# Second-norm transposed rows routed through a DRAM ring, with the early and half of the late split copies moved to GpSimd

A Trainium2 kernel in raw Bass, reviewed for correctness before it was run.

## The reference

~~~python
import numpy as np
import jax
import jax.numpy as jnp
def _softmax(x, axis=-1):
    return jax.nn.softmax(x, axis=axis)
def _gelu(x):
    return jax.nn.gelu(x, approximate=True)
def _silu(x):
    return jax.nn.silu(x)
def _sigmoid(x):
    return jax.nn.sigmoid(x)
def _layernorm(x, axis=-1, eps=1e-5):
    m = jnp.mean(x, axis=axis, keepdims=True)
    v = jnp.var(x, axis=axis, keepdims=True)
    return (x - m) / jnp.sqrt(v + eps)
def _scatter_add(tgt, idx, src, axis=0):
    return tgt.at[idx].add(src)
def _segment_sum(src, seg, n):
    return jax.ops.segment_sum(src, seg, n)
kernel_name = 'mk_conv_seq_d1_conv_nhwc96_23ea7d'
def setup_inputs(seed: int = 0):
    np.random.seed(seed)
    _w = jnp.asarray
    def _rec_inputs():
        import jax
        import jax.numpy as jnp
        _gk = jax.random.key(seed)
        x = -0.0002221 + 1 * jax.random.normal(jax.random.fold_in(_gk, 1), (4, 256, 256, 96), jnp.float32)
        return x
    x = _rec_inputs()
    def _L0_conv_setup():
        import jax, jax.numpy as jnp
        import numpy as np
        EMBED = 96
        HEADS = 3
        KD = EMBED // HEADS
        WIN = 8
        SHIFT = 4
        EPS = 1e-06
        def _ln(x, g, b):
            m = jnp.mean(x, axis=-1, keepdims=True)
            v = jnp.mean(jnp.square(x - m), axis=-1, keepdims=True)
            return (x - m) * jax.lax.rsqrt(v + EPS) * g + b
        key = jax.random.key(seed)
        ks = jax.random.split(key, 8)
        d = EMBED
        s = 0.02
        def rn(k, shape):
            return jax.random.normal(k, shape, jnp.float32) * s
        return {'x': jax.random.normal(ks[0], (4, 256, 256, d), jnp.float32), 'ln1_g': jnp.ones((d,), jnp.float32), 'ln1_b': jnp.zeros((d,), jnp.float32), 'wq': rn(ks[1], (d, HEADS, KD)), 'bq': jnp.zeros((HEADS, KD), jnp.float32), 'wk': rn(ks[2], (d, HEADS, KD)), 'bk': jnp.zeros((HEADS, KD), jnp.float32), 'wv': rn(ks[3], (d, HEADS, KD)), 'bv': jnp.zeros((HEADS, KD), jnp.float32), 'wo': rn(ks[4], (HEADS, KD, d)), 'bo': jnp.zeros((d,), jnp.float32), 'ln2_g': jnp.ones((d,), jnp.float32), 'ln2_b': jnp.zeros((d,), jnp.float32), 'w1': rn(ks[5], (d, 4 * d)), 'b1': jnp.zeros((4 * d,), jnp.float32), 'w2': rn(ks[6], (4 * d, d)), 'b2': jnp.zeros((d,), jnp.float32)}
    _L0_conv_all = _L0_conv_setup()
    _L0_conv_in = {k: v for k, v in _L0_conv_all.items() if k in ('ln1_g', 'ln1_b', 'wq', 'bq', 'wk', 'bk', 'wv', 'bv', 'wo', 'bo', 'ln2_g', 'ln2_b', 'w1', 'b1', 'w2', 'b2', )}
    del _L0_conv_all
    return {
        "x": x,
        "L0_conv_ln1_g": _L0_conv_in["ln1_g"],
        "L0_conv_ln1_b": _L0_conv_in["ln1_b"],
        "L0_conv_wq": _L0_conv_in["wq"],
        "L0_conv_bq": _L0_conv_in["bq"],
        "L0_conv_wk": _L0_conv_in["wk"],
        "L0_conv_bk": _L0_conv_in["bk"],
        "L0_conv_wv": _L0_conv_in["wv"],
        "L0_conv_bv": _L0_conv_in["bv"],
        "L0_conv_wo": _L0_conv_in["wo"],
        "L0_conv_bo": _L0_conv_in["bo"],
        "L0_conv_ln2_g": _L0_conv_in["ln2_g"],
        "L0_conv_ln2_b": _L0_conv_in["ln2_b"],
        "L0_conv_w1": _L0_conv_in["w1"],
        "L0_conv_b1": _L0_conv_in["b1"],
        "L0_conv_w2": _L0_conv_in["w2"],
        "L0_conv_b2": _L0_conv_in["b2"],
    }
def reference(x, L0_conv_ln1_g, L0_conv_ln1_b, L0_conv_wq, L0_conv_bq, L0_conv_wk, L0_conv_bk, L0_conv_wv, L0_conv_bv, L0_conv_wo, L0_conv_bo, L0_conv_ln2_g, L0_conv_ln2_b, L0_conv_w1, L0_conv_b1, L0_conv_w2, L0_conv_b2):
    import jax
    import jax.numpy as jnp
    def _L0_conv_ref(x, ln1_g, ln1_b, wq, bq, wk, bk, wv, bv, wo, bo, ln2_g, ln2_b, w1, b1, w2, b2):
        import jax, jax.numpy as jnp
        import numpy as np
        EMBED = 96
        HEADS = 3
        KD = EMBED // HEADS
        WIN = 8
        SHIFT = 4
        EPS = 1e-06
        def _ln(x, g, b):
            m = jnp.mean(x, axis=-1, keepdims=True)
            v = jnp.mean(jnp.square(x - m), axis=-1, keepdims=True)
            return (x - m) * jax.lax.rsqrt(v + EPS) * g + b
        B, H, W, C = x.shape
        xs = jnp.roll(x, shift=(-SHIFT, -SHIFT), axis=(1, 2))
        win = xs.reshape(B, H // WIN, WIN, W // WIN, WIN, C)
        win = win.transpose(0, 1, 3, 2, 4, 5).reshape(-1, WIN * WIN, C)
        h = _ln(win, ln1_g, ln1_b)
        q = jnp.einsum('ntc,chd->nthd', h, wq) + bq
        k = jnp.einsum('ntc,chd->nthd', h, wk) + bk
        v = jnp.einsum('ntc,chd->nthd', h, wv) + bv
        scores = jnp.einsum('nqhd,nkhd->nhqk', q, k) * (1.0 / np.sqrt(KD))
        attn = jax.nn.softmax(scores, axis=-1)
        o = jnp.einsum('nhqk,nkhd->nqhd', attn, v)
        attn_out = jnp.einsum('nqhd,hdc->nqc', o, wo) + bo
        win = win + attn_out
        h2 = _ln(win, ln2_g, ln2_b)
        mlp = jax.nn.gelu(h2 @ w1 + b1, approximate=False) @ w2 + b2
        win = win + mlp
        x2 = win.reshape(B, H // WIN, W // WIN, WIN, WIN, C)
        x2 = x2.transpose(0, 1, 3, 2, 4, 5).reshape(B, H, W, C)
        return jnp.roll(x2, shift=(SHIFT, SHIFT), axis=(1, 2))
    def _gn(v, G=32, eps=1e-5):
        B_, H_, W_, C_ = v.shape
        g = v.reshape(B_, H_, W_, G, C_ // G)
        m = jnp.mean(g, axis=(1, 2, 4), keepdims=True)
        s = jnp.var(g, axis=(1, 2, 4), keepdims=True)
        return ((g - m) / jnp.sqrt(s + eps)).reshape(v.shape)
    def _ln_c(v, eps=1e-6):
        m = jnp.mean(v, axis=-1, keepdims=True)
        s = jnp.var(v, axis=-1, keepdims=True)
        return (v - m) / jnp.sqrt(s + eps)
    def _ln_t(v, eps=1e-5):
        m = jnp.mean(v, axis=-1, keepdims=True)
        s = jnp.var(v, axis=-1, keepdims=True)
        return (v - m) / jnp.sqrt(s + eps)
    def _to_tokens(v):
        B_, H_, W_, C_ = v.shape
        return v.reshape(B_, H_ * W_, C_)
    def _from_tokens(t, like):
        return t.reshape(like.shape)
    x = _L0_conv_ref(x, L0_conv_ln1_g, L0_conv_ln1_b, L0_conv_wq, L0_conv_bq, L0_conv_wk, L0_conv_bk, L0_conv_wv, L0_conv_bv, L0_conv_wo, L0_conv_bo, L0_conv_ln2_g, L0_conv_ln2_b, L0_conv_w1, L0_conv_b1, L0_conv_w2, L0_conv_b2)
    return x
_drawn_inputs = setup_inputs
def setup_inputs(seed=0):
    import zlib
    import numpy as np
    out = dict(_drawn_inputs(seed))
    spreads = {'L0_conv_ln1_g': (1.0, 0.6),
     'L0_conv_ln1_b': (0.0, 0.8),
     'L0_conv_bq': (0.0, 0.8),
     'L0_conv_bk': (0.0, 0.8),
     'L0_conv_bv': (0.0, 0.372),
     'L0_conv_bo': (0.0, 0.1),
     'L0_conv_ln2_g': (1.0, 0.6),
     'L0_conv_ln2_b': (0.0, 0.8),
     'L0_conv_b1': (0.0, 0.423),
     'L0_conv_b2': (0.0, 0.1)}
    factors = {'L0_conv_wq': 8.0, 'L0_conv_wk': 8.0, 'L0_conv_wv': 8.0}
    for name, (base, spread) in spreads.items():
        noise = np.random.default_rng([zlib.crc32(name.encode()), seed]).standard_normal(out[name].shape)
        drawn = base * np.exp(spread * noise) if base else spread * noise
        out[name] = jnp.asarray(drawn.astype(out[name].dtype))
    for name, factor in factors.items():
        out[name] = (out[name] * factor).astype(out[name].dtype)
    return out
~~~

## The kernel before

This version passed the check below.

Parts that the change does not touch are left out, as marked.

~~~python
from contextlib import ExitStack
import concourse.bass as bass
from concourse import mybir
FP32 = mybir.dt.float32
FP32R = mybir.dt.float32r
ALU = mybir.AluOpType
ACT = mybir.ActivationFunctionType
AXIS = mybir.AxisListType
IMAGES, HEIGHT, WIDTH, C = 4, 256, 256, 96
HEADS, KD, WIN, SHIFT = 3, 32, 8, 4
F = 4 * C
FCHUNKS = F // 128
EPS = 1e-6
SCALE = KD ** -0.5
P = 128
WROWS = IMAGES * HEIGHT // WIN
UNITS = 2 * WROWS
WINDOWS = WIDTH // WIN // 2
WT = WIN * WIN
TOK = WINDOWS * WT
TILES = TOK // P
QUADS = WINDOWS // 4
BATCH = 16
BATCH_ROWS = BATCH // 2
BATCHES = UNITS // BATCH
SLOTS = 2 * BATCH
ROW = WIDTH * C
SEG = WIN * C
ONES = C
LOAD_DMAS = (2, 6)
SHARES = TOK // 2
GROUP = 4 * C
AHEAD = 3
LN_GROUP = 4
LN_OPS = 9
LN_CALLS = 12
BLOCK = 32
CBLOCKS = C // BLOCK
TBLOCKS = P // BLOCK
RUN = TILES * BLOCK
SPREAD_DMAS = CBLOCKS * TBLOCKS // 2
SPLIT_STEPS = ((0, 0), (1, 0), (0, 1))
def swin_block(nc, x, ln1_g, ln1_b, wq, bq, wk, bk, wv, bv, wo, bo, ln2_g, ln2_b, w1, b1, w2, b2, out):
    x_rows = x.rearrange("b (g r) w c -> (b g) r (w c)", r=SHIFT)
    out_rows = out.rearrange("b (g r) w c -> (b g) r (w c)", r=SHIFT)
    with ExitStack() as ctx:
        def sb(name, *shape, dtype=FP32):
            return ctx.enter_context(nc.sbuf_tensor(name, list(shape), dtype))
        def sb_split(name, *shape):
            return [sb(f"{name}_{half}", *shape, dtype=FP32R) for half in ("upper", "lower")]
        def sem(name):
            return ctx.enter_context(nc.semaphore(name))
        stream = sb("stream", P, SLOTS, SEG)
        normed1 = sb("normed1", P, TILES, C)
        normed2 = sb("normed2", P, TILES, C)
        hT = sb("hT", P, TOK)
        hT_split = sb_split("hT", P, TOK)
        qT = sb("qT", C, TOK)
        kT = sb("kT", C, TOK)
        v = sb("v", P, 2, QUADS, 2, C)
        probs = sb("probs", P, 2, HEADS, TILES, WT)
        probsT = sb("probsT", P, HEADS, QUADS, P)
        oT = sb("oT", P, TOK)
        h2T = [sb_split(f"h2T_{which}", P, TOK) for which in ("even", "odd")]
        gelu = [sb(f"gelu_{which}", P, FCHUNKS, TOK) for which in ("even", "odd")]
        def flat_tile(t):
            return t.rearrange("p t c -> p (t c)")
        turned_early = gelu[1][:, 2, 0:SEG]
        turned_late = flat_tile(normed1[:, :, :])
        raw_early = [gelu[0][0:C, 0, :], gelu[0][0:C, 1, :]]
        raw_late = [probsT[0:C, :, :, :].rearrange("c h q k -> c (h q k)")[:, 0:TOK], oT[0:C, :]]
        qkv_raw = gelu[1][0:C, 0, 0:3 * C].rearrange("c (i n) -> c i n", n=C)
        w1_raw = gelu[1][0:C, 1, 0:F]
        bias_rows = gelu[1][:, 2, 0:3 * C + F]
        w1_w = gelu[0][:, 0, 0:F]
        qkv_w = sb("qkv_w", P, 3, C)
        qk_split = sb_split("qk_split", P, 2, C)
        wo_w = sb("wo_w", P, C)
        w1_split = sb_split("w1_split", P, F)
        w2_w = sb("w2_w", P, FCHUNKS, C)
# ... lines 81 to 99 left out
        psum = ctx.enter_context(nc.psum_tensor("psum", [P, 8, 512], FP32))
        S_BANKS = (1, 5, 4)
        PT_BANKS = (2, 7, 3)
        T_BANKS = (1, 2)
        QK_BANKS = (0, 2, 7, 0)
        PV_BANKS = (3, 6)
        V_BANKS = (6, 5)
        O_BANKS = (3, 6)
        UP_BANKS = ((4, 5, 1), (2, 7, 3))
        DOWN_BANKS = (0, 6)
# ... lines 110 to 139 left out
        inv_ready = sem("inv_ready")
        probs_ready = sem("probs_ready")
        pt_done = sem("pt_done")
        pt_copied = sem("pt_copied")
        pv_done = sem("pv_done")
        oT_copied = sem("oT_copied")
        o_done = sem("o_done")
        attn_added = sem("attn_added")
        rstd2_ready = sem("rstd2_ready")
        ln2_ready = sem("ln2_ready")
        b2_added = sem("b2_added")
        h2_turned = sem("h2_turned")
        h2_spread = [sem("h2_spread_first"), sem("h2_spread_second")]
        h2T_upper_done = sem("h2T_upper_done")
        h2T_copied = sem("h2T_copied")
        up_done = sem("up_done")
        gelu_done = sem("gelu_done")
        down_done = sem("down_done")
        mlp_added = sem("mlp_added")
        N_WEIGHT_DMAS = 15
        block = ctx.enter_context(nc.Block())
        def wait_apart(eng, semaphore, count):
            eng.wait_ge(semaphore, count)
            eng.sem_inc(passed, 1)
        def pieces(row, half):
            upper = 2 * row + 1
            if isinstance(row, int):
# ... lines 167 to 169 left out
            for part, group in ((0, upper), (1, lower)):
# ... lines 171 to 173 left out
                else:
# ... lines 175 to 177 left out
                    yield group, 0, edge, 1, SHIFT * C, SHIFT * C
        def dram_and_sbuf(rows, row, half, slot):
            for group, col, first, n, width, at in pieces(row, half):
                dram = rows[group, :, col:col + n * width].rearrange("r (w e) -> w r e", e=width)
                yield dram, stream[first:first + 4 * n, slot, at:at + width]
        @block.sync
        def _(sp):
            for i, w in enumerate((wq, wk, wv)):
                sp.dma_start(qkv_raw[:, i, :], w.rearrange("c h d -> c (h d)")).then_inc(weights_in, 16)
            for i, b in enumerate((bq, bk, bv)):
                sp.dma_start(bias_rows[ONES:ONES + 1, i * C:(i + 1) * C],
                             b.rearrange("(a h) d -> a (h d)", a=1)).then_inc(weights_in, 16)
            sp.dma_start(bias_rows[ONES:ONES + 1, 3 * C:3 * C + F],
                         b1.rearrange("(a n) -> a n", a=1)).then_inc(weights_in, 16)
            sp.dma_start(w1_raw[:, :], w1).then_inc(weights_in, 16)
            for i, col in enumerate((ln1_g, ln1_b, ln2_g, ln2_b)):
                sp.dma_start(ln_cols[:, i:i + 1], col.rearrange("(c a) -> c a", a=1)).then_inc(weights_in, 16)
            sp.dma_start(w2_w[:, :, :], w2.rearrange("(j p) c -> p j c", p=P)).then_inc(weights_in, 16)
            sp.dma_start(b2_all[:, :], b2.partition_broadcast(P)).then_inc(weights_in, 16)
            sp.dma_start(wo_w[0:C, :], wo.rearrange("h d c -> (h d) c")).then_inc(weights_in, 16)
            def load(row, source_row, half):
                if not (isinstance(row, int) and row == 0):
                    wait_apart(sp, x_loaded[half], 16 * LOAD_DMAS[half] * row)
                slot = (2 * row + half) % SLOTS if isinstance(row, int) else (2 * row + half) & (SLOTS - 1)
                for dram, sbuf in dram_and_sbuf(x_rows, source_row, half, slot):
                    sp.dma_start(sbuf, dram).then_inc(x_loaded[half], 16)
            def store(row, half):
                wait_apart(sp, mlp_added, 2 * (2 * row + half + 1) + 1)
                slot = (2 * row + half) & (SLOTS - 1)
                for dram, sbuf in dram_and_sbuf(out_rows, row, half, slot):
                    sp.dma_start(dram, sbuf).then_inc(stored, 16)
            def spread_h2(u, source, raw, freed):
                wait_apart(sp, h2_turned, u + 1)
                if freed is not None:
                    wait_apart(sp, *freed)
                for tb in range(TBLOCKS):
                    for cb in range(CBLOCKS):
                        sp.dma_start(raw[BLOCK * cb:BLOCK * (cb + 1), RUN * tb:RUN * (tb + 1)],
                                     source[BLOCK * tb:BLOCK * (tb + 1), RUN * cb:RUN * (cb + 1)])\
                            .then_inc(h2_spread[tb // 2], 16)
            def spread_late(u, parity):
                spread_h2(u, turned_late, raw_late[parity], (h2T_copied, 2 * (u - 1)))
            def store_batch(batch_row):
                batch = 2 * batch_row
                spread_h2(batch, turned_early, raw_early[0], None)
                spread_h2(batch + 1, turned_early, raw_early[1], None)
                spread_h2(batch + 2, turned_early, raw_late[0], (pv_done, batch + BATCH))
                with sp.Fori(0, 6) as r:
                    for half in (0, 1):
                        spread_late(batch + 2 * r + half + 3, 1 - half)
                        store(batch_row + r, half)
                spread_late(batch + BATCH - 1, 1)
                for half in (0, 1):
                    store(batch_row + 6, half)
                for half in (0, 1):
                    store(batch_row + 7, half)
                wait_apart(sp, stored, 16 * sum(LOAD_DMAS) * (batch_row + BATCH_ROWS))
            for half in (0, 1):
                load(0, 0, half)
            with sp.Fori(1, 2 * BATCH_ROWS) as row:
                for half in (0, 1):
                    load(row, row, half)
            with sp.Fori(0, BATCHES - 2) as b:
                store_batch(b * BATCH_ROWS)
                with sp.Fori(0, BATCH_ROWS) as r:
                    for half in (0, 1):
                        row = b * BATCH_ROWS + r + 2 * BATCH_ROWS
                        load(row, row, half)
# ... lines 246 to 251 left out
        def _(pool):
            nc.gpsimd.memset(ident[:, :], 0.0).then_inc(ident_zeroed, 1)
            pool.wait_ge(ident_zeroed, 1)
            nc.gpsimd.affine_select(out=ident[:, :], in_=ident[:, :], compare_op=ALU.not_equal, fill=1.0,
                                    base=0, pattern=[[-1, P]], channel_multiplier=1).then_inc(consts_set, 1)
            def normalise_probs(u, buffer):
                pool.wait_ge(inv_ready, u + 1)
                for h in range(HEADS):
                    block_h = probs[:, buffer, h, :, :]
                    inv = prob_inv[:, h, :].unsqueeze(2).to_broadcast((P, TILES, WT))
                    nc.gpsimd.tensor_tensor(block_h, block_h, inv, ALU.mult).then_inc(probs_ready, 1)
            def unite_hT(u):
                pool.wait_ge(hT_copied, 2 * (u + 1))
                if not (isinstance(u, int) and u == 0):
                    pool.wait_ge(v_done, 2 * u)
                nc.gpsimd.tensor_tensor(hT[0:C, :], hT_split[0][0:C, :], hT_split[1][0:C, :], ALU.add)\
                    .then_inc(hT_united, 1)
            def finish_statistics(at, stats, first, units, mean_factor, mean, rstd):
                n = units * TILES
                def flat(t):
                    return t[:, first:first + units, :].rearrange("p u t -> p (u t)")
                def field(k):
                    return stats[:, first:first + units, :, k].rearrange("p u t -> p (u t)")
                nc.gpsimd.tensor_tensor(mean_gap[:, 0:n], field(1), field(4), ALU.subtract).then_inc(ln_step, 1)
                nc.gpsimd.tensor_tensor(spread[:, 0:n], field(2), field(5), ALU.add).then_inc(ln_step, 1)
                nc.gpsimd.tensor_tensor(mean_sum[:, 0:n], field(1), field(4), ALU.add).then_inc(ln_step, 1)
                pool.wait_ge(ln_step, at + 1)
                nc.gpsimd.tensor_tensor(gap_square[:, 0:n], mean_gap[:, 0:n], mean_gap[:, 0:n], ALU.mult)\
                    .then_inc(ln_step, 1)
                wait_apart(pool, ln_step, at + 2)
                nc.gpsimd.tensor_scalar(spread[:, 0:n], spread[:, 0:n], 1.0 / C, EPS, ALU.mult, ALU.add)\
                    .then_inc(ln_step, 1)
                wait_apart(pool, ln_step, at + 3)
                nc.gpsimd.tensor_scalar(mean, mean_sum[:, 0:n], mean_factor, 1.0, ALU.mult, ALU.mult)\
                    .then_inc(ln_step, 1)
                wait_apart(pool, ln_step, at + 4)
                nc.gpsimd.tensor_scalar(gap_square[:, 0:n], gap_square[:, 0:n], 0.25, 1.0, ALU.mult, ALU.mult)\
                    .then_inc(ln_step, 1)
                pool.wait_ge(ln_step, at + 7)
                nc.gpsimd.tensor_tensor(variance[:, 0:n], spread[:, 0:n], gap_square[:, 0:n], ALU.add)\
                    .then_inc(ln_step, 1)
                pool.wait_ge(ln_step, at + 8)
                nc.gpsimd.tensor_tensor(flat(rstd), variance[:, 0:n], minus_half[:, 0:n], ALU.pow)\
                    .then_inc(ln_step, 1)
            def finish1(call, u, first, units):
                pool.wait_ge(stats1_done, u + units)
                at = LN_OPS * call
                finish_statistics(at, stats1, first, units, -0.5, minus_mean[:, 0:units * TILES], rstd1)
                pool.wait_ge(ln_step, at + LN_OPS)
                nc.gpsimd.tensor_tensor(shift1[:, first:first + units, :], minus_mean[:, 0:units * TILES].rearrange("p (u t) -> p u t", t=TILES),
                                        rstd1[:, first:first + units, :], ALU.mult).then_inc(rstd1_ready, units)
            def finish2(call, u, first, units):
                pool.wait_ge(stats2_done, u + units)
                at = LN_OPS * call
                finish_statistics(at, stats2, first, units, 0.5,
                                  mean2[:, first:first + units, :].rearrange("p u t -> p (u t)"), rstd2)
                pool.wait_ge(ln_step, at + LN_OPS)
                pool.sem_inc(rstd2_ready, units)
            def normalise2(b, u, index):
                def per_tile(stat):
                    return stat[:, index, :].unsqueeze(2).to_broadcast((P, TILES, C))
                wait_apart(pool, rstd2_ready, u + 1)
                if index:
                    wait_apart(pool, h2_turned, u)
                nc.gpsimd.tensor_tensor(normed2[:, :, :],
                                        stream[:, u & (SLOTS - 1), :].rearrange("p (t c) -> p t c", c=C),
                                        per_tile(mean2), ALU.subtract).then_inc(centre_step, 1)
                pool.wait_ge(centre_step, AHEAD * b + index + 1)
                nc.gpsimd.tensor_tensor(normed2[:, :, :], normed2[:, :, :], per_tile(rstd2), ALU.mult)\
                    .then_inc(ln2_ready, 1)
            def add_b2(u):
                wait_apart(pool, ln2_ready, u + 1)
                now = stream[:, u & (SLOTS - 1), :].rearrange("p (t c) -> p t c", c=C)
                nc.gpsimd.tensor_tensor(now, now, b2_all[:, :].unsqueeze(1).to_broadcast((P, TILES, C)),
                                        ALU.add).then_inc(b2_added, 1)
            pool.wait_ge(consts_set, 4)
            finish1(0, 0, 0, AHEAD)
            unite_hT(0)
            finish1(1, AHEAD, AHEAD, LN_GROUP)
            unite_hT(1)
            normalise_probs(0, 0)
            finish1(2, 7, 7, LN_GROUP)
            finish1(3, 11, 11, LN_GROUP)
            finish1(4, 15, 15, 1)
            with pool.Fori(0, BATCHES) as b:
                batch = b * BATCH
                call = LN_CALLS * b + 5
                for s in range(BATCH):
# ... lines 340 to 344 left out
                    if s == 5:
                        finish1(call + 1, batch + BATCH, 0, 2)
                    if s == 6:
                        normalise2(b, batch + 1, 1)
                    if s == 7:
                        finish1(call + 2, batch + BATCH + 2, 2, 1)
                    if s == 8:
                        finish2(call + 3, batch + 2, 2, 2)
                    if s == 9:
                        normalise2(b, batch + 2, 2)
                    if s == 10:
                        finish2(call + 4, batch + 4, 4, 2)
                    if s == 12:
                        finish2(call + 5, batch + 6, 6, 2)
                    normalise_probs(batch + s + 1, (s + 1) % 2)
                for j in range(BATCH):
                    add_b2(batch + j)
                    if j in (1, 3):
                        first = 8 + 2 * (j - 1)
                        finish2(call + 6 + j // 2, batch + first, first, LN_GROUP)
                    if j in (6, 9, 12):
                        at = j // 3 - 2
                        first = AHEAD + LN_GROUP * at
                        finish1(call + 8 + at, batch + BATCH + first, first, LN_GROUP)
                    if j == 14:
                        finish1(call + 11, batch + 2 * BATCH - 1, BATCH - 1, 1)
        @block.tensor
        def _(pe):
            pe.wait_ge(weights_in, 16 * (N_WEIGHT_DMAS + 1))
            nc.tensor.matmul(psum[ONES:ONES + 1, 0, 0:3 * C], ln_cols[:, 1:2],
# ... lines 375 to 442 left out
            def transpose_probs(u, h, buffer, first):
# ... lines 444 to 455 left out
                last.then_inc(pt_done, 1)
            def attend(u, buffer, first):
                wait_apart(pe, pt_copied, HEADS * (u + 1))
                if not first:
                    wait_apart(pe, attn_added, 2 * u)
                for quad in range(QUADS):
                    for w in range(2):
                        at = (2 * quad + w) * WT
                        for parity in range(2):
                            keys = slice(WT * parity, WT * (parity + 1))
                            for h in range(HEADS):
                                last = nc.tensor.matmul(
                                    psum[KD * h:KD * (h + 1), PV_BANKS[parity], at:at + WT],
                                    v[keys, buffer, quad, w, KD * h:KD * (h + 1)],
                                    probsT[keys, h, quad, WT * w:WT * (w + 1)], start=True, stop=True)
                last.then_inc(pv_done, 1)
            def project_out(u, g):
                if g == 0:
# ... lines 474 to 483 left out
                last.then_inc(o_done, 1)
            def attention_step(u, half, first):
                back, middle, front = u, u + 1, u + 2
                if not absent(middle):
# ... lines 488 to 497 left out
                    attend(back, half, first)
                if not absent(front):
                    project_qk(front, 2)
                    project_qk(front, 3)
                for g in range(2):
                    transpose1(u + 3, g)
                if not absent(front):
                    project_v(front)
                if not absent(back):
                    project_out(back, 0)
                    project_out(back, 1)
            def up(u, parity, part, steady):
                pe.wait_ge(h2T_copied, 2 * u + 1 + part)
                if steady:
                    wait_apart(pe, gelu_done, 2 * FCHUNKS * u - FCHUNKS * (1 - part))
                for j in range(FCHUNKS):
                    for step, (w, h) in enumerate(SPLIT_STEPS):
                        last = nc.tensor.matmul(psum[:, UP_BANKS[part][j], :],
                                                w1_split[w][:, j * P:(j + 1) * P],
                                                h2T[parity][h][:, part * SHARES:(part + 1) * SHARES],
                                                start=(step == 0), stop=(step == 2))
                    last.then_inc(up_done, 1)
            def down(u, parity, steady):
                pe.wait_ge(gelu_done, 2 * FCHUNKS * (u + 1))
                for part in range(2):
                    if steady:
                        pe.wait_ge(mlp_added, 2 * u + part)
                    for t in range(TILES // 2):
                        c = part * (TILES // 2) + t
# ... lines 527 to 532 left out
                    last.then_inc(down_done, 1)
            def mlp_step(u, parity):
                up(u, parity, 1, True)
                up(u + 1, 1 - parity, 0, True)
# ... lines 537 to 563 left out
        def _(act):
# ... lines 565 to 590 left out
            def copy_probsT(u, h):
                act.wait_ge(pt_done, HEADS * u + h + 1)
                nc.scalar.activation(probsT[:, h, :, :].rearrange("p q k -> p (q k)"),
                                     psum[:, PT_BANKS[h], :], ACT.Copy).then_inc(pt_copied, 1)
            def copy_v(u, buffer, g):
                act.wait_ge(v_done, 2 * u + g + 1)
                nc.scalar.activation(v[:, buffer, 2 * g:2 * g + 2, :, :].rearrange("p q w c -> p (q w c)"),
                                     psum[:, V_BANKS[g], 0:GROUP], ACT.Copy).then_inc(v_copied, 1)
            def exps(u, buffer, h):
                act.wait_ge(shift_done, HEADS * u + h + 1)
                block_p = probs[:, buffer, h, :, :]
                nc.scalar.activation(block_p, block_p, ACT.Exp, scale=SCALE).then_inc(exp_done, 1)
            def copy_oT(u, parity):
                act.wait_ge(pv_done, u + 1)
                ordered = oT[0:C, :].rearrange("c (k n a r) -> c a n k r", k=16, a=2, r=4)
                nc.scalar.activation(
# ... lines 607 to 609 left out
            def attention_step(u, half, index):
# ... lines 611 to 631 left out
                if not absent(front):
                    copy_v(front, half, 0)
                    copy_v(front, half, 1)
                    copy_qk(front, 3)
            def gelus(u, parity, part):
                for j in range(FCHUNKS):
                    act.wait_ge(up_done, 2 * FCHUNKS * u + FCHUNKS * part + j + 1)
                    in_rows = gelu[parity][:, j, :].rearrange("p (t b i) -> p b t i", b=TBLOCKS, i=BLOCK)
                    nc.scalar.activation(
                        in_rows[:, 2 * part:2 * part + 2, :, :],
                        psum[:, UP_BANKS[part][j], :].rearrange("p (b t i) -> p b t i", b=2, i=BLOCK),
                        ACT.Gelu).then_inc(gelu_done, 1)
            def copy_h2T_upper(u, parity):
                for g in range(2):
                    tokens = slice(g * SHARES, (g + 1) * SHARES)
                    act.wait_ge(h2_spread[g], 16 * SPREAD_DMAS * (u + 1))
                    nc.scalar.activation(h2T[parity][0][0:C, tokens], raw_late[parity][:, tokens], ACT.Copy)\
                        .then_inc(h2T_upper_done, 1)
            act.wait_ge(rows_cleared, 5)
            act.dma_start(wo_w[ONES:ONES + 1, :], bo.rearrange("(a n) -> a n", a=1)).then_inc(weights_in, 16)
            act.wait_ge(consts_set, 4)
            nc.scalar.preload_act_table_set("natural_log_exp_and_others")
            for u in range(-AHEAD, 0):
                attention_step(u, u % 2, u + AHEAD)
            with act.Fori(0, BATCHES) as b:
                batch = b * BATCH
                nc.scalar.preload_act_table_set("natural_log_exp_and_others")
                with act.Fori(0, BATCH_ROWS) as r:
# ... lines 660 to 673 left out
        def _(dve):
            nc.vector.memset(minus_half[:, :], -0.5).then_inc(consts_set, 1)
            for rows in (qkv_w[C:P, :, :], wo_w[C:P, :], w1_w[C:P, :], hT[C:P, :], oT[C:P, :]):
                nc.vector.memset(rows, 0.0).then_inc(rows_cleared, 1)
            dve.wait_ge(rows_cleared, 5)
            for t in (hT, oT):
                nc.vector.memset(t[ONES:ONES + 1, :], 1.0).then_inc(consts_set, 1)
            dve.wait_ge(weights_in, 16 * (N_WEIGHT_DMAS + 1))
            nc.vector.tensor_scalar(qkv_w[0:C, :, :].rearrange("c i n -> c (i n)"),
                                    qkv_raw[:, :, :].rearrange("c i n -> c (i n)"),
                                    ln_cols[:, 0:1], None, ALU.mult).then_inc(weights_ready, 1)
            nc.vector.tensor_scalar(w1_w[0:C, :], w1_raw[:, :], ln_cols[:, 2:3], None, ALU.mult)\
                .then_inc(weights_ready, 1)
            dve.wait_ge(bias_folded, 1)
            dve.wait_ge(consts_set, 4)
            for upper, lower in (hT_split, *h2T):
                nc.vector.tensor_copy(upper[C:P, :], oT[C:P, :])
# ... lines 691 to 694 left out
            nc.vector.tensor_tensor(w1_w[ONES:ONES + 1, :], psum[ONES:ONES + 1, 1, 0:F],
                                    bias_rows[ONES:ONES + 1, 3 * C:3 * C + F], ALU.add)\
                .then_inc(weights_ready, 1)
            dve.wait_ge(weights_ready, 4)
            split = ((w1_w[:, :], [half[:, :] for half in w1_split]),
                     (qkv_w[:, 0:2, :], [half[:, :, :] for half in qk_split]))
# ... lines 701 to 717 left out
            def copy_hT_lower(u, g):
                upper, lower = [half[0:C, :].rearrange("c (w k r) -> c k w r", w=WINDOWS, r=4)
                                for half in hT_split]
                dve.wait_ge(hT_upper_copied, 2 * u + g + 1)
                rows = slice(8 * g, 8 * (g + 1))
                nc.vector.tensor_tensor(
                    lower[:, rows, :, :],
                    psum[0:C, T_BANKS[g], :].rearrange("c (k w r) -> c k w r", k=8, r=4),
                    upper[:, rows, :, :], ALU.subtract).then_inc(hT_copied, 1)
            def maxima(u, h):
                if h == 0:
                    dve.wait_ge(scores_done, u + 1)
                nc.vector.tensor_reduce(
                    row_max[:, h, :], psum[:, S_BANKS[h], :].rearrange("p (t k) -> p t k", k=WT),
                    AXIS.X, ALU.max).then_inc(max_step, 1)
            def shift(u, buffer, h):
                dve.wait_ge(max_step, HEADS * u + h + 1)
                nc.vector.tensor_tensor(
                    probs[:, buffer, h, :, :], psum[:, S_BANKS[h], :].rearrange("p (t k) -> p t k", k=WT),
                    row_max[:, h, :].unsqueeze(2).to_broadcast((P, TILES, WT)),
                    ALU.subtract).then_inc(shift_done, 1)
            def sums(u, buffer, h):
                dve.wait_ge(exp_done, HEADS * u + h + 1)
                nc.vector.tensor_reduce(prob_sum[:, h, :], probs[:, buffer, h, :, :],
                                        AXIS.X, ALU.add).then_inc(sum_step, 1)
            def invert_sums(u):
                dve.wait_ge(sum_step, HEADS * (u + 1))
                if not (isinstance(u, int) and u == 0):
                    dve.wait_ge(probs_ready, HEADS * u)
                nc.vector.reciprocal(
                    prob_inv[:, :, :].rearrange("p h t -> p (h t)"),
                    prob_sum[:, :, :].rearrange("p h t -> p (h t)")).then_inc(inv_ready, 1)
            def add_into_stream(u, banks, g, added):
                part = stream[:, slot_of(u), g * GROUP:(g + 1) * GROUP]
                nc.vector.tensor_tensor(part, part, psum[:, banks[g], 0:GROUP], ALU.add).then_inc(added, 1)
            def add_attention(u, g):
                dve.wait_ge(o_done, 2 * u + g + 1)
                add_into_stream(u, O_BANKS, g, attn_added)
            def statistics2(u, index):
                wait_apart(dve, attn_added, 2 * (u + 1))
                statistics(u, index, stats2, stats2_done)
            def normalise2(u, index):
                wait_apart(dve, h2_turned, u)
                dve.wait_ge(rstd2_ready, u + 1)
                nc.vector.tensor_tensor(normed2[:, :, :],
                                        stream[:, slot_of(u), :].rearrange("p (t c) -> p t c", c=C),
                                        mean2[:, index, :].unsqueeze(2).to_broadcast((P, TILES, C)),
                                        ALU.subtract).then_inc(centre2_step, 1)
            def scale2(b, u, index):
                dve.wait_ge(centre2_step, (BATCH - AHEAD) * b + index - AHEAD + 1)
                nc.vector.tensor_tensor(normed2[:, :, :], normed2[:, :, :],
                                        rstd2[:, index, :].unsqueeze(2).to_broadcast((P, TILES, C)),
                                        ALU.mult).then_inc(ln2_ready, 1)
            def turn_h2(u, turned, first):
                dve.wait_ge(ln2_ready, u + 1)
                if not first:
                    for half in h2_spread:
                        wait_apart(dve, half, 16 * SPREAD_DMAS * u)
                nc.vector.transpose(turned.rearrange("p (b t i) -> p t b i", b=CBLOCKS, i=BLOCK),
                                    normed2[:, :, :].rearrange("p t (b i) -> p t b i", i=BLOCK))\
                    .then_inc(h2_turned, 1)
            def copy_h2T_upper(u, parity):
                for g in range(2):
                    tokens = slice(g * SHARES, (g + 1) * SHARES)
                    dve.wait_ge(h2_spread[g], 16 * SPREAD_DMAS * (u + 1))
                    nc.vector.tensor_copy(h2T[parity][0][0:C, tokens], raw_early[parity][:, tokens])\
                        .then_inc(h2T_upper_done, 1)
            def copy_h2T_lower(u, parity, raw):
                for g in range(2):
                    tokens = slice(g * SHARES, (g + 1) * SHARES)
                    dve.wait_ge(h2T_upper_done, 2 * u + g + 1)
                    nc.vector.tensor_tensor(h2T[parity][1][0:C, tokens], raw[parity][:, tokens],
                                            h2T[parity][0][0:C, tokens], ALU.subtract).then_inc(h2T_copied, 1)
            def add_mlp(u):
                dve.wait_ge(b2_added, u + 1)
                for g in range(2):
                    dve.wait_ge(down_done, 2 * u + g + 1)
                    add_into_stream(u, DOWN_BANKS, g, mlp_added)
            def attention_step(u, half):
                back, middle = u, u + 1
                if not absent(middle):
                    for h in range(HEADS):
                        maxima(middle, h)
                        shift(middle, 1 - half, h)
                    for h in range(HEADS):
# ... lines 803 to 819 left out
            with dve.Fori(0, BATCHES) as b:
                batch_row = b * BATCH_ROWS
                batch = b * BATCH
                def whole_step(s):
                    attention_step(batch + s, s % 2)
                    statistics2(batch + s, s)
                for s in range(2):
                    whole_step(s)
                for n in range(AHEAD):
                    whole_step(2 + n)
                    statistics1(batch + BATCH + n, n, batch_row + BATCH_ROWS + n // 2, n % 2)
                whole_step(5)
                turn_h2(batch, turned_early, True)
                whole_step(6)
                copy_h2T_upper(batch, 0)
                whole_step(7)
                copy_h2T_lower(batch, 0, raw_early)
                whole_step(8)
                turn_h2(batch + 1, turned_early, False)
                whole_step(9)
                copy_h2T_upper(batch + 1, 1)
                whole_step(10)
                copy_h2T_lower(batch + 1, 1, raw_early)
                whole_step(11)
                turn_h2(batch + 2, turned_early, False)
                with dve.Fori(6, 8) as r:
                    for half in (0, 1):
                        attention_step(batch + 2 * r + half, half)
                        statistics2(batch + 2 * r + half, 2 * r + half)
                def mlp_step(j, parity, row, half):
                    normalise2(batch + j + 3, j + 3)
                    scale2(b, batch + j + 3, j + 3)
                    turn_h2(batch + j + 3, turned_late, False)
                    statistics1(batch + BATCH + AHEAD + j, AHEAD + j, batch_row + BATCH_ROWS + row, half)
                    copy_h2T_lower(batch + j + 2, parity, raw_late)
                    add_mlp(batch + j)
                with dve.Fori(0, 6) as k:
                    for odd in (0, 1):
                        mlp_step(2 * k + odd, odd, k + 1 + odd, 1 - odd)
                mlp_step(12, 0, 7, 1)
                copy_h2T_lower(batch + BATCH - 1, 1, raw_late)
                add_mlp(batch + BATCH - 3)
                add_mlp(batch + BATCH - 2)
                add_mlp(batch + BATCH - 1)
_INS = ["x", "L0_conv_ln1_g", "L0_conv_ln1_b", "L0_conv_wq", "L0_conv_bq", "L0_conv_wk", "L0_conv_bk",
        "L0_conv_wv", "L0_conv_bv", "L0_conv_wo", "L0_conv_bo", "L0_conv_ln2_g", "L0_conv_ln2_b",
        "L0_conv_w1", "L0_conv_b1", "L0_conv_w2", "L0_conv_b2"]
def kernel(**inputs):
    import numpy as np
    import concourse.bacc as bacc
    from concourse.bass_utils import run_bass_kernel_spmd
    nc = bacc.Bacc("TRN2", target_bir_lowering=False, num_devices=1)
    arrays, args = {}, []
    for name in _INS:
        a = np.ascontiguousarray(inputs[name])
        arrays[f"in_{name}"] = a
        args.append(nc.dram_tensor(f"in_{name}", a.shape, mybir.dt.from_np(a.dtype), kind="ExternalInput").ap())
    out = nc.dram_tensor("out", (IMAGES, HEIGHT, WIDTH, C), FP32, kind="ExternalOutput").ap()
# ... lines 878 to 881 left out
~~~

## The change

The twelve small SBUF-to-SBUF block DMAs per unit are replaced by three stores into a four-place DRAM ring and one 96-row load back. That cuts the DMA count from twelve to four and lets the turned buffer be reused as soon as its stores have left. The upper and lower float32r copies of the two early units move from VectorE to GpSimd. For late units, GpSimd takes the second half of the lower copy, so VectorE has less to do in both phases. `h2_left`, `h2_back`, `h2T_upper_early` and two `h2T_ready` semaphores replace the old counts.

~~~diff
--- before.py
+++ after.py
@@ -37,9 +37,9 @@
 BLOCK = 32
 CBLOCKS = C // BLOCK
 TBLOCKS = P // BLOCK
 RUN = TILES * BLOCK
-SPREAD_DMAS = CBLOCKS * TBLOCKS // 2
+RING = 4
 SPLIT_STEPS = ((0, 0), (1, 0), (0, 1))
 def swin_block(nc, x, ln1_g, ln1_b, wq, bq, wk, bk, wv, bv, wo, bo, ln2_g, ln2_b, w1, b1, w2, b2, out):
     x_rows = x.rearrange("b (g r) w c -> (b g) r (w c)", r=SHIFT)
     out_rows = out.rearrange("b (g r) w c -> (b g) r (w c)", r=SHIFT)
@@ -64,8 +64,9 @@
         h2T = [sb_split(f"h2T_{which}", P, TOK) for which in ("even", "odd")]
         gelu = [sb(f"gelu_{which}", P, FCHUNKS, TOK) for which in ("even", "odd")]
         def flat_tile(t):
             return t.rearrange("p t c -> p (t c)")
+        turned_dram = nc.dram_tensor("turned_rows", (RING, CBLOCKS, BLOCK, TBLOCKS, RUN), FP32, kind="Internal").ap()
         turned_early = gelu[1][:, 2, 0:SEG]
         turned_late = flat_tile(normed1[:, :, :])
         raw_early = [gelu[0][0:C, 0, :], gelu[0][0:C, 1, :]]
         raw_late = [probsT[0:C, :, :, :].rearrange("c h q k -> c (h q k)")[:, 0:TOK], oT[0:C, :]]
@@ -148,11 +149,13 @@
         rstd2_ready = sem("rstd2_ready")
         ln2_ready = sem("ln2_ready")
         b2_added = sem("b2_added")
         h2_turned = sem("h2_turned")
-        h2_spread = [sem("h2_spread_first"), sem("h2_spread_second")]
+        h2_left = sem("h2_left")
+        h2_back = sem("h2_back")
+        h2T_upper_early = sem("h2T_upper_early")
         h2T_upper_done = sem("h2T_upper_done")
-        h2T_copied = sem("h2T_copied")
+        h2T_ready = [sem("h2T_ready_first"), sem("h2T_ready_second")]
         up_done = sem("up_done")
         gelu_done = sem("gelu_done")
         down_done = sem("down_done")
         mlp_added = sem("mlp_added")
@@ -205,33 +208,38 @@
                 wait_apart(sp, mlp_added, 2 * (2 * row + half + 1) + 1)
                 slot = (2 * row + half) & (SLOTS - 1)
                 for dram, sbuf in dram_and_sbuf(out_rows, row, half, slot):
                     sp.dma_start(dram, sbuf).then_inc(stored, 16)
-            def spread_h2(u, source, raw, freed):
+            def send_turned(u, source, place):
                 wait_apart(sp, h2_turned, u + 1)
-                if freed is not None:
-                    wait_apart(sp, *freed)
-                for tb in range(TBLOCKS):
-                    for cb in range(CBLOCKS):
-                        sp.dma_start(raw[BLOCK * cb:BLOCK * (cb + 1), RUN * tb:RUN * (tb + 1)],
-                                     source[BLOCK * tb:BLOCK * (tb + 1), RUN * cb:RUN * (cb + 1)])\
-                            .then_inc(h2_spread[tb // 2], 16)
-            def spread_late(u, parity):
-                spread_h2(u, turned_late, raw_late[parity], (h2T_copied, 2 * (u - 1)))
+                for cb in range(CBLOCKS):
+                    sp.dma_start(turned_dram[place, cb].rearrange("c t x -> t c x"),
+                                 source[:, RUN * cb:RUN * (cb + 1)]).then_inc(h2_left, 16)
+            def fetch_turned(u, raw, place):
+                wait_apart(sp, h2_left, 16 * CBLOCKS * (u + 1))
+                sp.dma_start(raw, turned_dram[place].rearrange("b c t x -> (b c) (t x)")).then_inc(h2_back, 16)
+            def fetch_late(u, place):
+                for ready in h2T_ready:
+                    wait_apart(sp, ready, u - 1)
+                fetch_turned(u, raw_late[place % 2], place)
             def store_batch(batch_row):
                 batch = 2 * batch_row
-                spread_h2(batch, turned_early, raw_early[0], None)
-                spread_h2(batch + 1, turned_early, raw_early[1], None)
-                spread_h2(batch + 2, turned_early, raw_late[0], (pv_done, batch + BATCH))
-                with sp.Fori(0, 6) as r:
+                for n in range(2):
+                    send_turned(batch + n, turned_early, n)
+                    fetch_turned(batch + n, raw_early[n], n)
+                send_turned(batch + 2, turned_early, 2)
+                wait_apart(sp, pv_done, batch + BATCH)
+                fetch_turned(batch + 2, raw_late[0], 2)
+                send_turned(batch + 3, turned_late, 3)
+                fetch_late(batch + 3, 3)
+                with sp.Fori(0, 3) as q:
+                    for n in range(RING):
+                        store(batch_row + 2 * q + n // 2, n % 2)
+                        send_turned(batch + 4 * q + n + 4, turned_late, n)
+                        fetch_late(batch + 4 * q + n + 4, n)
+                for row in (6, 7):
                     for half in (0, 1):
-                        spread_late(batch + 2 * r + half + 3, 1 - half)
-                        store(batch_row + r, half)
-                spread_late(batch + BATCH - 1, 1)
-                for half in (0, 1):
-                    store(batch_row + 6, half)
-                for half in (0, 1):
-                    store(batch_row + 7, half)
+                        store(batch_row + row, half)
                 wait_apart(sp, stored, 16 * sum(LOAD_DMAS) * (batch_row + BATCH_ROWS))
             for half in (0, 1):
                 load(0, 0, half)
             with sp.Fori(1, 2 * BATCH_ROWS) as row:
@@ -318,8 +326,23 @@
                                         per_tile(mean2), ALU.subtract).then_inc(centre_step, 1)
                 pool.wait_ge(centre_step, AHEAD * b + index + 1)
                 nc.gpsimd.tensor_tensor(normed2[:, :, :], normed2[:, :, :], per_tile(rstd2), ALU.mult)\
                     .then_inc(ln2_ready, 1)
+            def copy_h2T_early(u, parity):
+                wait_apart(pool, h2_back, 16 * (u + 1))
+                whole, upper, lower = raw_early[parity], h2T[parity][0][0:C, :], h2T[parity][1][0:C, :]
+                nc.gpsimd.tensor_copy(upper, whole).then_inc(h2T_upper_early, 1)
+                return whole, upper, lower
+            def lower_early(b, u, parity, parts):
+                whole, upper, lower = parts
+                pool.wait_ge(h2T_upper_early, 2 * b + parity + 1)
+                nc.gpsimd.tensor_tensor(lower, whole, upper, ALU.subtract).then_inc(h2T_ready[0], 1)
+                pool.sem_inc(h2T_ready[1], 1)
+            def copy_h2T_lower(b, j, u, parity):
+                second = slice(SHARES, 2 * SHARES)
+                wait_apart(pool, h2T_upper_done, 2 * (BATCH - 2) * b + 2 * (j - 2) + 2)
+                nc.gpsimd.tensor_tensor(h2T[parity][1][0:C, second], raw_late[parity][:, second],
+                                        h2T[parity][0][0:C, second], ALU.subtract).then_inc(h2T_ready[1], 1)
             def add_b2(u):
                 wait_apart(pool, ln2_ready, u + 1)
                 now = stream[:, u & (SLOTS - 1), :].rearrange("p (t c) -> p t c", c=C)
                 nc.gpsimd.tensor_tensor(now, now, b2_all[:, :].unsqueeze(1).to_broadcast((P, TILES, C)),
@@ -353,13 +376,19 @@
                     if s == 9:
                         normalise2(b, batch + 2, 2)
                     if s == 10:
                         finish2(call + 4, batch + 4, 4, 2)
+                    if s == 11:
+                        lower_early(b, batch, 0, copy_h2T_early(batch, 0))
                     if s == 12:
                         finish2(call + 5, batch + 6, 6, 2)
+                    if s == 13:
+                        lower_early(b, batch + 1, 1, copy_h2T_early(batch + 1, 1))
                     normalise_probs(batch + s + 1, (s + 1) % 2)
                 for j in range(BATCH):
                     add_b2(batch + j)
+                    if j < BATCH - 2:
+                        copy_h2T_lower(b, j + 2, batch + j + 2, j % 2)
                     if j in (1, 3):
                         first = 8 + 2 * (j - 1)
                         finish2(call + 6 + j // 2, batch + first, first, LN_GROUP)
                     if j in (6, 9, 12):
@@ -506,9 +535,9 @@
                 if not absent(back):
                     project_out(back, 0)
                     project_out(back, 1)
             def up(u, parity, part, steady):
-                pe.wait_ge(h2T_copied, 2 * u + 1 + part)
+                pe.wait_ge(h2T_ready[part], u + 1)
                 if steady:
                     wait_apart(pe, gelu_done, 2 * FCHUNKS * u - FCHUNKS * (1 - part))
                 for j in range(FCHUNKS):
                     for step, (w, h) in enumerate(SPLIT_STEPS):
@@ -641,11 +670,11 @@
                         in_rows[:, 2 * part:2 * part + 2, :, :],
                         psum[:, UP_BANKS[part][j], :].rearrange("p (b t i) -> p b t i", b=2, i=BLOCK),
                         ACT.Gelu).then_inc(gelu_done, 1)
             def copy_h2T_upper(u, parity):
+                act.wait_ge(h2_back, 16 * (u + 1))
                 for g in range(2):
                     tokens = slice(g * SHARES, (g + 1) * SHARES)
-                    act.wait_ge(h2_spread[g], 16 * SPREAD_DMAS * (u + 1))
                     nc.scalar.activation(h2T[parity][0][0:C, tokens], raw_late[parity][:, tokens], ACT.Copy)\
                         .then_inc(h2T_upper_done, 1)
             act.wait_ge(rows_cleared, 5)
             act.dma_start(wo_w[ONES:ONES + 1, :], bo.rearrange("(a n) -> a n", a=1)).then_inc(weights_in, 16)
@@ -770,25 +799,17 @@
                                         ALU.mult).then_inc(ln2_ready, 1)
             def turn_h2(u, turned, first):
                 dve.wait_ge(ln2_ready, u + 1)
                 if not first:
-                    for half in h2_spread:
-                        wait_apart(dve, half, 16 * SPREAD_DMAS * u)
+                    wait_apart(dve, h2_left, 16 * CBLOCKS * u)
                 nc.vector.transpose(turned.rearrange("p (b t i) -> p t b i", b=CBLOCKS, i=BLOCK),
                                     normed2[:, :, :].rearrange("p t (b i) -> p t b i", i=BLOCK))\
                     .then_inc(h2_turned, 1)
-            def copy_h2T_upper(u, parity):
-                for g in range(2):
-                    tokens = slice(g * SHARES, (g + 1) * SHARES)
-                    dve.wait_ge(h2_spread[g], 16 * SPREAD_DMAS * (u + 1))
-                    nc.vector.tensor_copy(h2T[parity][0][0:C, tokens], raw_early[parity][:, tokens])\
-                        .then_inc(h2T_upper_done, 1)
-            def copy_h2T_lower(u, parity, raw):
-                for g in range(2):
-                    tokens = slice(g * SHARES, (g + 1) * SHARES)
-                    dve.wait_ge(h2T_upper_done, 2 * u + g + 1)
-                    nc.vector.tensor_tensor(h2T[parity][1][0:C, tokens], raw[parity][:, tokens],
-                                            h2T[parity][0][0:C, tokens], ALU.subtract).then_inc(h2T_copied, 1)
+            def copy_h2T_lower(b, j, parity):
+                first = slice(0, SHARES)
+                dve.wait_ge(h2T_upper_done, 2 * (BATCH - 2) * b + 2 * (j - 2) + 1)
+                nc.vector.tensor_tensor(h2T[parity][1][0:C, first], raw_late[parity][:, first],
+                                        h2T[parity][0][0:C, first], ALU.subtract).then_inc(h2T_ready[0], 1)
             def add_mlp(u):
                 dve.wait_ge(b2_added, u + 1)
                 for g in range(2):
                     dve.wait_ge(down_done, 2 * u + g + 1)
@@ -830,17 +851,13 @@
                     statistics1(batch + BATCH + n, n, batch_row + BATCH_ROWS + n // 2, n % 2)
                 whole_step(5)
                 turn_h2(batch, turned_early, True)
                 whole_step(6)
-                copy_h2T_upper(batch, 0)
                 whole_step(7)
-                copy_h2T_lower(batch, 0, raw_early)
                 whole_step(8)
                 turn_h2(batch + 1, turned_early, False)
                 whole_step(9)
-                copy_h2T_upper(batch + 1, 1)
                 whole_step(10)
-                copy_h2T_lower(batch + 1, 1, raw_early)
                 whole_step(11)
                 turn_h2(batch + 2, turned_early, False)
                 with dve.Fori(6, 8) as r:
                     for half in (0, 1):
@@ -850,15 +867,15 @@
                     normalise2(batch + j + 3, j + 3)
                     scale2(b, batch + j + 3, j + 3)
                     turn_h2(batch + j + 3, turned_late, False)
                     statistics1(batch + BATCH + AHEAD + j, AHEAD + j, batch_row + BATCH_ROWS + row, half)
-                    copy_h2T_lower(batch + j + 2, parity, raw_late)
+                    copy_h2T_lower(b, j + 2, parity)
                     add_mlp(batch + j)
                 with dve.Fori(0, 6) as k:
                     for odd in (0, 1):
                         mlp_step(2 * k + odd, odd, k + 1 + odd, 1 - odd)
                 mlp_step(12, 0, 7, 1)
-                copy_h2T_lower(batch + BATCH - 1, 1, raw_late)
+                copy_h2T_lower(b, BATCH - 1, 1)
                 add_mlp(batch + BATCH - 3)
                 add_mlp(batch + BATCH - 2)
                 add_mlp(batch + BATCH - 1)
 _INS = ["x", "L0_conv_ln1_g", "L0_conv_ln1_b", "L0_conv_wq", "L0_conv_bq", "L0_conv_wk", "L0_conv_bk",
~~~

## The check

The check is the build for the chip, then a run in the instruction-level simulator with its race detector on. The run must end, and the outputs must be finite and agree with the reference within bounds. The ways it can end:

A. it passes
B. a data race: two accesses to the same memory (SBUF, PSUM or DRAM) that nothing orders, a PSUM bank conflict among them
C. a semaphore race: a wait that different increments can meet, or an increment or clear that is not ordered with a wait and can change what the wait sees
D. deadlock or hang: instructions wait on each other for ever, whether the build finds the cycle, the simulator stops, or the run times out
E. NaN or inf turns up in an output or on the way
F. wrong values: finite, but they differ from the reference by more than the check allows
G. a read of memory that was never written or still holds another tile's data, or an access out of bounds
H. the build refuses the kernel: no space, an operand or instruction that the hardware rules do not allow, or a check of the builder such as low-precision accumulation
I. the chip stops the program with an error

## The review, before the run

**Layout.** `turned_dram[place, cb]` viewed as `t c x` pairs partition 32t+c with (t, c). The load back therefore puts `source[32t+c, 256cb+x]` at `raw[32cb+c, 256t+x]`, as the block DMAs did. A 3-D DRAM view against a 2-D SBUF slice is already used in `dram_and_sbuf`. Safe.

**SP order and trips.** The sequence is send 3, then store k and send k+4 for k = 0..11, then stores 12..15. This matches the old order. Places follow u mod 4 and parities follow `place % 2`. No new deadlock appears: Pool at s=11 and s=13 needs only turns made after VectorE steps 5 and 8. `add_b2(j)` sits behind the lower copy of unit j+1 only.

**`h2_left`.** Each unit adds 48. SP waits for `16 * CBLOCKS * (u + 1)` before each fetch, so no two units' stores overlap. VectorE's reuse wait of 48u is exact. Safe.

**DRAM ring.** Before send(u) in the `Fori` loop, `fetch_late(u-1)` has waited for both `h2T_ready` at u-2. Units up to u-3 are therefore copied, and fetch(u-4) is finished. Safe.

**`h2T_upper_done`.** ScalarE alone now adds 2 for each of 14 units. The waits 28b+2(j-2)+1 and +2 agree.

**`h2T_ready`.** `pool.sem_inc(h2T_ready[1], 1)` does not wait for the subtract before it. PE runs part 0 first and waits on `h2T_ready[0]`, which the subtract itself raises. SP waits on both. VectorE's first late increment follows `invert_sums(batch+16)`, which needs `normalise_probs(batch+15)` on Pool at s=14, after `lower_early` at s=13. The increments are chained.

**Aliased buffers.**
- `raw_early[1]` lies in `gelu[0]`. PE's transposes of unit batch+15 need Pool's s=14, so the gelu writes come after Pool's reads.
- `probsT` is guarded by `pv_done`.
- `oT` and `normed1` are guarded because VectorE has passed `o_done` for unit batch+15.
- Next-batch writers follow PE's `up(batch+15)`, which waits for both ready counts.

**Numerics.** The split is unchanged. GpSimd now writes float32r tiles, a small build or rounding risk.

**`h2_back`, the least trusted place.** Every fetch adds 16 to this one semaphore, and consumers wait for `16 * (u + 1)`. That count names fetch(u) only if fetch(u+1) cannot be issued before fetch(u) has landed.

The old code had that guarantee: `turn_h2` waited for all of the previous unit's `h2_spread`. The new `turn_h2` waits only for `h2_left`, which says nothing about the load back.

Take batch 0:
- fetch(0) is issued after VectorE's step 5.
- fetch(1) needs turn 1 after step 8, its own stores, and nothing else.
- The only wait on fetch(0) is Pool's at s=11, `h2_back >= 16`.
- VectorE's step 8 needs Pool only as far as s=8, so the Pool wait does not come before fetch(1).

Both fetches may be outstanding, and 16 can be made up from either or from a mixture. By then Pool has consumed unit 10's `inv_ready`, so the count may already stand at 32.

The late loop repeats this. `fetch_late(u)` waits for ready at u-1, which proves fetch(u-2) landed, not fetch(u-1). ScalarE's `act.wait_ge(h2_back, 16 * (u + 1))` is ambiguous against fetch(u+1). One pair is safe: fetch(2) follows `pv_done` 16, which follows Pool's s=13 wait.

The Trainium skill's page "DMA: Bandwidth & Descriptors" says completion is not FIFO per issuing engine and that two in-flight DMAs sharing a semaphore can satisfy a wait early. Other code here respects this. `load` waits for the previous row on `x_loaded[half]` before issuing the next. The old spread used two semaphores for its two halves rather than an intermediate count on one.

In simulated time a fetch probably lands well before the next is issued, so values should be right. A detector working from ordering would still object. It passes only if DMAs on one queue are taken as completing in order. The cure would be an SP wait for `h2_back` at 16u before fetch(u), or one semaphore per place.

Chances: A 0.25, B 0.06, C 0.58, D 0.03, E 0.01, F 0.03, G 0.01, H 0.02, I 0.01.

Forecast: C.

## The result

The version failed with a semaphore race.

~~~text
SemaphoreRace: Pool (I-2364) waits for semaphore $144 h2_back >= 16, which can be met by SP (I-212) (incremented it to 16) and also by SP (I-224) (incremented it to 32): on hardware the wait may pass after either.
~~~

## The repair

A later version passed the same check. Against the failing version:

~~~diff
--- before.py
+++ after.py
@@ -145,19 +145,19 @@
         pv_done = sem("pv_done")
         oT_copied = sem("oT_copied")
         o_done = sem("o_done")
         attn_added = sem("attn_added")
         rstd2_ready = sem("rstd2_ready")
         ln2_ready = sem("ln2_ready")
         b2_added = sem("b2_added")
         h2_turned = sem("h2_turned")
         h2_left = sem("h2_left")
-        h2_back = sem("h2_back")
+        h2_back = [sem("h2_back_even"), sem("h2_back_odd")]
         h2T_upper_early = sem("h2T_upper_early")
         h2T_upper_done = sem("h2T_upper_done")
         h2T_ready = [sem("h2T_ready_first"), sem("h2T_ready_second")]
         up_done = sem("up_done")
         gelu_done = sem("gelu_done")
         down_done = sem("down_done")
         mlp_added = sem("mlp_added")
         N_WEIGHT_DMAS = 15
         block = ctx.enter_context(nc.Block())
@@ -210,19 +210,20 @@
                 for dram, sbuf in dram_and_sbuf(out_rows, row, half, slot):
                     sp.dma_start(dram, sbuf).then_inc(stored, 16)
             def send_turned(u, source, place):
                 wait_apart(sp, h2_turned, u + 1)
                 for cb in range(CBLOCKS):
                     sp.dma_start(turned_dram[place, cb].rearrange("c t x -> t c x"),
                                  source[:, RUN * cb:RUN * (cb + 1)]).then_inc(h2_left, 16)
             def fetch_turned(u, raw, place):
                 wait_apart(sp, h2_left, 16 * CBLOCKS * (u + 1))
-                sp.dma_start(raw, turned_dram[place].rearrange("b c t x -> (b c) (t x)")).then_inc(h2_back, 16)
+                sp.dma_start(raw, turned_dram[place].rearrange("b c t x -> (b c) (t x)"))\
+                    .then_inc(h2_back[place % 2], 16)
             def fetch_late(u, place):
                 for ready in h2T_ready:
                     wait_apart(sp, ready, u - 1)
                 fetch_turned(u, raw_late[place % 2], place)
             def store_batch(batch_row):
                 batch = 2 * batch_row
                 for n in range(2):
                     send_turned(batch + n, turned_early, n)
                     fetch_turned(batch + n, raw_early[n], n)
@@ -322,19 +323,19 @@
                 if index:
                     wait_apart(pool, h2_turned, u)
                 nc.gpsimd.tensor_tensor(normed2[:, :, :],
                                         stream[:, u & (SLOTS - 1), :].rearrange("p (t c) -> p t c", c=C),
                                         per_tile(mean2), ALU.subtract).then_inc(centre_step, 1)
                 pool.wait_ge(centre_step, AHEAD * b + index + 1)
                 nc.gpsimd.tensor_tensor(normed2[:, :, :], normed2[:, :, :], per_tile(rstd2), ALU.mult)\
                     .then_inc(ln2_ready, 1)
             def copy_h2T_early(u, parity):
-                wait_apart(pool, h2_back, 16 * (u + 1))
+                wait_apart(pool, h2_back[parity], 8 * (u - parity) + 16)
                 whole, upper, lower = raw_early[parity], h2T[parity][0][0:C, :], h2T[parity][1][0:C, :]
                 nc.gpsimd.tensor_copy(upper, whole).then_inc(h2T_upper_early, 1)
                 return whole, upper, lower
             def lower_early(b, u, parity, parts):
                 whole, upper, lower = parts
                 pool.wait_ge(h2T_upper_early, 2 * b + parity + 1)
                 nc.gpsimd.tensor_tensor(lower, whole, upper, ALU.subtract).then_inc(h2T_ready[0], 1)
                 pool.sem_inc(h2T_ready[1], 1)
             def copy_h2T_lower(b, j, u, parity):
@@ -665,19 +666,19 @@
             def gelus(u, parity, part):
                 for j in range(FCHUNKS):
                     act.wait_ge(up_done, 2 * FCHUNKS * u + FCHUNKS * part + j + 1)
                     in_rows = gelu[parity][:, j, :].rearrange("p (t b i) -> p b t i", b=TBLOCKS, i=BLOCK)
                     nc.scalar.activation(
                         in_rows[:, 2 * part:2 * part + 2, :, :],
                         psum[:, UP_BANKS[part][j], :].rearrange("p (b t i) -> p b t i", b=2, i=BLOCK),
                         ACT.Gelu).then_inc(gelu_done, 1)
             def copy_h2T_upper(u, parity):
-                act.wait_ge(h2_back, 16 * (u + 1))
+                act.wait_ge(h2_back[parity], 8 * (u - parity) + 16)
                 for g in range(2):
                     tokens = slice(g * SHARES, (g + 1) * SHARES)
                     nc.scalar.activation(h2T[parity][0][0:C, tokens], raw_late[parity][:, tokens], ACT.Copy)\
                         .then_inc(h2T_upper_done, 1)
             act.wait_ge(rows_cleared, 5)
             act.dma_start(wo_w[ONES:ONES + 1, :], bo.rearrange("(a n) -> a n", a=1)).then_inc(weights_in, 16)
             act.wait_ge(consts_set, 4)
             nc.scalar.preload_act_table_set("natural_log_exp_and_others")
             for u in range(-AHEAD, 0):
~~~

## Why

**The fault.** In the failing version one semaphore counts every load back from the DRAM ring. `fetch_turned` ends with `.then_inc(h2_back, 16)` for every unit, and consumers ask for `16 * (u + 1)`. That number stands for "fetch(u) has landed" only if fetch(u+1) cannot have added to the count before fetch(u) has landed. For most units no line gives that order; fetch(2) and the first fetch of the next batch are held back by other waits.

**How the message comes about.** `wait_apart(pool, h2_back, 16 * (u + 1))` asks for 16 only at u = 0. That is `copy_h2T_early(batch, 0)` at `s == 11` of the first batch. The two SP instructions named are the first two increments, to 16 and to 32, so they are fetch(0) and fetch(1).

On SP the order is:
1. send(0), then fetch(0), which waits for `h2_left` at 48.
2. send(1), which waits for `h2_turned` at 2.
3. fetch(1), which waits for `h2_left` at 96.

VectorE's second turn, after `whole_step(8)`, waits for `ln2_ready` at 2 and, of the DMA counts, only for `h2_left` at 48 × 1. That proves the stores of unit 0 have left for DRAM, and says nothing about the load back. So fetch(1) can be in flight or finished while Pool has still not passed its wait for 16. Either DMA, or a mixture of their increments, can satisfy it.

The removed code did not have this gap. For every unit but the first of a batch, `turn_h2` waited for both `h2_spread` semaphores at `16 * SPREAD_DMAS * u`, so all of unit u−1's spread had landed before unit u was turned and sent.

**The late loop has the same shape.** `fetch_late(u + 1)` waits for `h2T_ready` at u, which covers units up to u−1 and not fetch(u). ScalarE's `act.wait_ge(h2_back, 16 * (u + 1))` can therefore also be met by the next fetch. The tool named only the first place, so whether it would have reported this one was not run.

**The repair.** `h2_back = [sem("h2_back_even"), sem("h2_back_odd")]` splits the count, and `.then_inc(h2_back[place % 2], 16)` selects by place. Place is u mod 4 and a batch has 16 units, so place parity equals unit parity. The waits become `8 * (u - parity) + 16`, which is 16 × ((u − parity)/2 + 1): 16 for units 0 and 1, 32 for units 2 and 3.

The next increment on the same semaphore is now fetch(u+2), and the existing code already holds that back:
- For `fetch_late(u + 2)`, SP waits for both `h2T_ready` at u+1. That means unit u was copied, so its consumer had passed its wait.
- fetch(2) waits for `pv_done` at `batch + BATCH`. That follows Pool's `normalise_probs` of unit 15 at s = 14, after the waits at s = 11 and s = 13. The probability transpose's own waits are left out, so this link is inferred.
- The first two fetches of the next batch come on SP after this batch's last stores, which wait for `mlp_added` and so follow the copies of units 14 and 15. Parts of that chain are left out too, so it is also inferred.

At most one fetch per semaphore is thus unconfirmed. This is a cure and not a silenced check, because each count now has one possible source. All changed lines serve it. The ring, `h2_left` and `h2T_ready` are untouched, and the repaired version passed.

**Not settled.** No run shows wrong values in the failing version. In the simulator fetch(0) raised the count to 16 first, as the message records.

## On a chip

Harm is possible on a chip: the Trainium skill's page "DMA: Bandwidth & Descriptors" says a wait can pass early when two in-flight DMAs share a semaphore, and reports stale data seen that way on trn2. Here some engines could post for both fetches before a slow one finishes the earlier fetch, and the copies into `h2T` would then take old bytes from `raw_early` or `raw_late`. How often the two fetches really overlap is not shown; fetch(0) may usually land long before.

## The review in hindsight

The forecast was right, and for the tool's reason. The deciding step was asking what `16 * (u + 1)` on `h2_back` assumes, then comparing the old `turn_h2` wait on `h2_spread` with the new one on `h2_left`. Working batch 0 through gave exactly the reported pair: Pool's wait for 16 against fetch(0) and fetch(1).

One detail is true but could be sharper. The review says Pool has consumed "unit 10's `inv_ready`" by s = 11. Step s = 10 ends in `normalise_probs(batch + s + 1, ...)`, so Pool has consumed unit 11's as well. The conclusion is unchanged, since that puts VectorE later still, past the turn of unit 1.

Of its two proposed cures, "one semaphore per place" is more than was needed. Two by parity were enough, because `fetch_late` already confirms the unit two back and the `pv_done` wait holds back fetch(2). That bound could have been read from its own remark that ready at u−1 "proves fetch(u-2) landed".

## What to carry to other kernels

When a change replaces DMAs or a buffer-reuse wait, list what the old wait also ordered. Here it kept each transfer's completion ahead of the next transfer, and the new wait covered only the first hop. For every DMA semaphore with a running count that is waited on at an intermediate value, find the line that stops the first DMA beyond that value from being issued until the DMAs that the value counts are confirmed, since completion is not FIFO even from one issuing engine. If existing waits confirm only the DMA k back, consider k semaphores in rotation, and check that every issue, loop boundaries included, has such a wait.
